# A change to a kernel

A Trainium2 kernel in Tile for eight cores. Each change is traced through the code before it is run; then its result is given, and at the end why.

## The inputs

From the reference program:

~~~python
kernel_name = 'mk_decoder_postln_d1_seqx_r4_c6a8c0'
~~~

The reference program's inputs, by name, type and shape, before any split over the cores:

~~~text
x: bfloat16 [16, 128, 256]
ctx_1024: bfloat16 [16, 128, 256]
L0_attn_w_q: bfloat16 [256, 1024]
L0_attn_w_k: bfloat16 [256, 1024]
L0_attn_w_v: bfloat16 [256, 1024]
L0_attn_w_o: bfloat16 [1024, 256]
L0_xattn_Wq: bfloat16 [256, 1024]
L0_xattn_Wk: bfloat16 [256, 1024]
L0_xattn_Wv: bfloat16 [256, 1024]
L0_xattn_Wo: bfloat16 [1024, 256]
L0_ffn_router_kernel_DE: bfloat16 [256, 8]
L0_ffn_kernel_gating_EDF: bfloat16 [8, 256, 512]
L0_ffn_kernel_up_EDF: bfloat16 [8, 256, 512]
L0_ffn_kernel_down_EFD: bfloat16 [8, 512, 256]
~~~

## The kernel

This version passes the check below. Lines that stand in the diff are not repeated here, as marked.

~~~python
import ml_dtypes
import numpy as np
from concourse import mybir
from concourse.libnrt import get_dma_mask_from_physical, logical_to_physical_core_id, PhysicalAddress
BF = mybir.dt.bfloat16
HF = mybir.dt.float16
F32 = mybir.dt.float32
ALU = mybir.AluOpType
# ... lines 9 to 14 stand in the diff
    pos = np.arange(128)
    cls = (pos // 64) * 4 + pos % 4
    ok = (cls[:, None] // 4 == cls[None] // 4) | (cls[:, None] % 4 == cls[None] % 4)
    onehot = (np.arange(8)[:, None] == cls[None]).astype(np.float32)
    dis = np.zeros((8, 128), np.float32)
    for c in range(8):
        rep = np.where(cls == c)[0][0]
        dis[c] = np.where(ok[rep], 0.0, -BIG)
    ident = np.eye(128, dtype=np.float32)
    nm = np.zeros((128, 128), np.float32)
    ma = np.zeros((128, 128), np.float32)
    sel = np.zeros((128, 8, 128), np.float32)
    for base in (0, 64):
        nm[:, base + 16 : base + 24] = dis.T
        ma[base + 16 : base + 24] = dis
        for p in range(8):
            sel[base + p, p] = -1.0
            sel[base + 16 : base + 24, p] = onehot
    head = np.concatenate([ident, nm, ma], axis=1)
    return head.astype(ml_dtypes.bfloat16), sel.reshape(128, 1024).astype(ml_dtypes.bfloat16)
def kernel(tc, ins, outs):
    nc = tc.nc
    out = outs[0]
    head_np, sel_np = _consts()
    head_d = nc.inline_tensor(head_np, name="c_head")
    sel_d = nc.inline_tensor(sel_np, name="c_sel")
# ... lines 41 to 51 stand in the diff
        sel = pool.tile([128, 8, 128], BF, name="sel")
        wq = pool.tile([128, 2, 1024], BF, name="wq")
        wk = pool.tile([128, 2, 1024], BF, name="wk")
        wv = pool.tile([128, 2, 1024], BF, name="wv")
        wo = pool.tile([128, 8, 256], BF, name="wo")
        xwq = pool.tile([128, 2, 1024], BF, name="xwq")
        xwk = pool.tile([128, 2, 1024], BF, name="xwk")
        xwv = pool.tile([128, 2, 1024], BF, name="xwv")
        xwo = pool.tile([128, 8, 256], BF, name="xwo")
        wr = pool.tile([128, 2, 8], BF, name="wr")
        wg = [pool.tile([128, 2, 512], BF, name=f"wg{e}") for e in range(8)]
        wu = [pool.tile([128, 2, 512], BF, name=f"wu{e}") for e in range(8)]
        wd = [pool.tile([128, 4, 256], BF, name=f"wd{e}") for e in range(8)]
        def kview(name, h=None):
            a = ins[name]
            a = a[:, :] if h is None else a[:, h * 512 : (h + 1) * 512]
            return a.rearrange("(k p) n -> p k n", p=128)
        nc.sync.dma_start(out=x_sb[:], in_=ins["x"][:, :, :].rearrange("b t d -> t b d"))
        nc.scalar.dma_start(out=head[:], in_=head_d[:])
        for h in range(2):
            s = slice(h * 512, (h + 1) * 512)
            nc.sync.dma_start(out=wq[:, :, s], in_=kview("L0_attn_w_q", h))
            nc.sync.dma_start(out=wk[:, :, s], in_=kview("L0_attn_w_k", h))
            if h == 0:
                nc.sync.dma_start(out=sel[:], in_=sel_d[:].rearrange("p (a b) -> p a b", a=8))
            nc.sync.dma_start(out=wv[:, :, s], in_=kview("L0_attn_w_v", h))
        nc.sync.dma_start(out=c_sb[:], in_=ins["ctx_1024"][:, :, :].rearrange("b t d -> t b d"))
        nc.sync.dma_start(out=wo[:], in_=ins["L0_attn_w_o"][:, :].rearrange("(c p) n -> p c n", p=128))
        nc.sync.dma_start(out=xwk[:], in_=kview("L0_xattn_Wk"))
        nc.sync.dma_start(out=xwq[:], in_=kview("L0_xattn_Wq"))
        nc.sync.dma_start(out=xwv[:], in_=kview("L0_xattn_Wv"))
        nc.sync.dma_start(out=xwo[:], in_=ins["L0_xattn_Wo"][:, :].rearrange("(c p) n -> p c n", p=128))
        nc.sync.dma_start(out=wr[:], in_=ins["L0_ffn_router_kernel_DE"][:, :].rearrange("(k p) n -> p k n", p=128))
        for e in range(8):
            nc.sync.dma_start(out=wg[e][:], in_=ins["L0_ffn_kernel_gating_EDF"][e, :, :].rearrange("(k p) n -> p k n", p=128))
            nc.sync.dma_start(out=wu[e][:], in_=ins["L0_ffn_kernel_up_EDF"][e, :, :].rearrange("(k p) n -> p k n", p=128))
            nc.sync.dma_start(out=wd[e][:], in_=ins["L0_ffn_kernel_down_EFD"][e, :, :].rearrange("(c p) n -> p c n", p=128))
        identb = head[:, 0:128]
        nm0 = head[:, 128:256]
        ma = head[:, 256:384]
        identh = pool.tile([128, 128], HF, name="identh")
        nc.vector.tensor_copy(identh[:], identb)
        half = pool.tile([128, 1], F32, name="half")
        nc.gpsimd.memset(half[:], -0.5)
        nms = {}
        for a in range(2):
            for b in range(2):
                for g in range(2):
                    t = pool.tile([128, 128], BF, name=f"nm{a}{b}{g}")
                    nms[a, b, g] = t
                    if a == 0:
                        nc.gpsimd.tensor_copy(t[:], nm0)
                    else:
                        nc.gpsimd.memset(t[:], 0.0)
        every = pool.tile([128, 2, 7, 256], BF, name="every")
# ... lines 107 to 117 stand in the diff
        for a in range(2):
            nc.gpsimd.memset(va[a][:, :, :, 64:65], 1.0)
        srcT = [pool.tile([128, 2, 256], BF, name=f"srcT{a}") for a in range(2)]
        o_sb = {}
        oT = {}
        for a in range(2):
# ... lines 124 to 130 stand in the diff
        x2h = [pool.tile([128, 256], HF, name=f"x2h{b}") for b in range(2)]
        x2l = [pool.tile([128, 256], HF, name=f"x2l{b}") for b in range(2)]
        x2T = [pool.tile([128, 2, 2, 128], HF, name=f"x2T{b}") for b in range(2)]
# ... lines 134 to 401 stand in the diff
                rank = arm.logical % 8
                root = logical_to_physical_core_id(arm.logical - rank, arm.node_id_4)
                if rank:
                    pa = PhysicalAddress.from_phys(root, node_id=arm.node_id_4)
                    for b in range(2):
                        cc.remote_dma(
                            every[:, b, rank - 1, :], mine[b][:], remote_sem=cc.sems[b],
                            pid=pa.pnc, routing_id=pa.rid,
                            dma_engine_mask=get_dma_mask_from_physical(me, root),
                        )
                else:
                    cc.wait_entry_barrier(synchronizes=[every[:]])
                    total = 0
                    for r in range(1, 8):
                        p = logical_to_physical_core_id(arm.logical + r, arm.node_id_4)
                        total += bin(get_dma_mask_from_physical(p, int(arm) % 128)).count("1")
                    for b in range(2):
                        cc.wait_inc(cc.sems[b], total, acquire=[every[:, b]])
        for b in range(2):
            nc.sync.dma_start(out=out[b, :, :], in_=mine[b][:])
        for b in range(2):
            nc.sync.dma_start(
                out=out[:, :, :].rearrange("(r b) t d -> b t r d", b=2)[b, :, 1:8, :], in_=every[:, b],
            )
~~~

## The check

Each version is built for the chip and then run in the instruction-level simulator with its race detector on. The run must end, and the outputs must be finite and agree with the reference within bounds. A version can fail by a data race, a semaphore race, a deadlock, NaN or inf, wrong values, a read of memory that it has not written, or a refusal by the build. The simulator fills memory that was never written with NaN and refuses most reads of bytes that still belong to an earlier tile. Tile gives a tile its slot at its first write; tiles of one tag take their slots in the order in which the code first writes them, while other ready work may be reordered; a deadlock over slots is found when the kernel is built. The race detector takes semaphore waits and drains, with what follows from them, as order. Queue order serves between TensorE's matmuls and transposes, except in the row-tile case below; on another engine it does not order a compute instruction's write after an earlier compute instruction's read, whatever the distance. It also counts as data races, when nothing orders them, two engines on one PSUM bank and 32-partition quadrant, reads included; two matmuls from different row tiles of one tiling mode into one bank and quadrant; and two Pool instructions in which different Q7 cores both read or both write the same 16 partitions, the cores being counted from each operand's start partition. A wait on an engine's compute instruction covers its earlier compute instructions. Most reads of SBUF or PSUM bytes last written under another tensor's name are refused, padding included.

## Change 1, to the kernel above

~~~diff
--- before.py
+++ after.py
@@ -9,6 +9,41 @@
 ACTF = mybir.ActivationFunctionType
 BIG = 1.0e30
 SHARD = ("core_a", "core_b", "hbm")
+ORDER = """
+tin 0@P0; tinE 0@D; Q 2@P0; Q 0@P1; QE 2@A; K 0 0@P2; QE 0@A; K 0 2@P0; KE 0 0@A; KE 0 2@A; V 0 0 0@P1;
+S 0 1 0@P02; VE 0 0 0@A; Q 6@P3; M 0 1 0 1@D; Q 4@P1; M 0 1 0 0@D; QE 6@A; K 0 6@P2; QE 4@A; T 0 1 0@P0;
+K 0 4@P3; KE 0 6@A; TE 0 1 0@D; V 0 1 1@P0; KE 0 4@A; S 0 0 0@P21; VE 0 1 1@A; S 0 0 1@P34; M 0 0 0 1@D;
+S 0 1 1@P05; M 0 0 1 1@D; V 0 1 0@P1; M 0 1 1 0@D; ST 0 1 0@P46; VE 0 1 0@A; M 0 1 1 1@D; tin 1@P0;
+X 0 1 0 0@A; M 0 0 0 0@D; T 0 1 1@P5; V 0 0 1@P1; X 0 1 0 1@A; TE 0 1 1@D; tinE 1@D; T 0 0 0@P2;
+ST 0 1 1@P54; VE 0 0 1@A; TE 0 0 0@D; M 0 0 1 0@D; ST 0 0 0@P20; X 0 1 1 0@A; T 0 0 1@P3; X 0 1 1 1@A;
+AV 0 1 0@P16; TE 0 0 1@D; K 1 4@P5; X 0 0 0 0@A; N 0 1 0@D; AV 0 1 1@P43; X 0 0 0 1@A; ST 0 0 1@P27;
+KE 1 4@A; N 0 1 1@D; AV 0 0 0@P16; X 0 0 1 1@A; OT 0 1 0@P5; N 0 0 0@D; X 0 0 1 0@A; OT 0 1 1@P3; K 1 6@P7;
+OTE 0 1 1@A; AV 0 0 1@P24; OTE 0 1 0@D; KE 1 6@A; OT 0 0 0@P3; N 0 0 1@D; O 0 1@P5; OTE 0 0 0@A; OT 0 0 1@P2;
+LN 0 1@D; K 1 0@P4; OTE 0 0 1@A; V 1 0 1@P3; KE 1 0@A; PW 0 1@G; O 0 0@P2; VE 1 0 1@A; HI 0 1@D; LO 0 1@A;
+X1T 1@P3; K 1 2@P4; LN 0 0@D; X1E 1@A; LOS 0 1@G; XQ 1 0@P3; KE 1 2@A; PW 0 0@G; XQ 1 4@P5; XQE 1 0@A;
+HI 0 0@D; V 1 1 0@P4; XQE 1 4@A; X1T 0@P3; LO 0 0@A; S 1 1 0@P71; VE 1 1 0@D; S 1 1 1@P56; X1E 0@A;
+LOS 0 0@D; V 1 0 0@P2; M 1 1 1 0@D; XQ 0 0@P3; VE 1 0 0@A; M 1 1 0 1@D; V 1 1 1@P5; XQE 0 0@A; M 1 1 1 1@D;
+XQ 0 4@P1; VE 1 1 1@A; M 1 1 0 0@D; S 1 0 0@P32; XQE 0 4@A; T 1 1 1@P5; M 1 0 0 1@D; T 1 1 0@P7; TE 1 1 1@A;
+S 1 0 1@P16; TE 1 1 0@A; M 1 0 0 0@D; ST 1 1 1@P54; ST 1 1 0@P27; M 1 0 1 1@D; X 1 1 1 0@A; T 1 0 0@P3;
+X 1 1 1 1@A; M 1 0 1 0@D; X 1 1 0 1@A; TE 1 0 0@D; AV 1 1 1@P46; T 1 0 1@P3; X 1 1 0 0@A; ST 1 0 0@P15;
+N 1 1 1@D; TE 1 0 1@A; AV 1 1 0@P27; X 1 0 0 1@A; ST 1 0 1@P30; N 1 1 0@D; X 1 0 0 0@A; OT 1 1 1@P5;
+X 1 0 1 0@A; AV 1 0 0@P14; OTE 1 1 1@D; X 1 0 1 1@A; OT 1 1 0@P2; N 1 0 0@D; OTE 1 1 0@A; AV 1 0 1@P05;
+O 1 1@P2; N 1 0 1@D; OT 1 0 1@P0; LN 1 1@D; OT 1 0 0@P5; OTE 1 0 1@A; OTE 1 0 0@D; PW 1 1@G; O 1 0@P5;
+HI 1 1@D; LO 1 1@A; X2T 1 0@P0; LN 1 0@D; Y 1@P1; LOS 1 1@G; X2E 1 0@A; GG 1 4@P0; PW 1 0@G; GG 1 2@P2;
+SI 1 4@A; HI 1 0@D; X2T 1 1@P4; GG 1 0@P3; SI 1 2@A; X2E 1 1@D; LO 1 0@A; GG 1 5@P0; SI 1 0@A; R 1@P2;
+LOS 1 0@D; GG 1 1@P5; SI 1 5@A; R1 1@D; X2T 0 1@P3; GG 1 3@P4; SI 1 1@A; X2E 0 1@D; R2 1@A; X2T 0 0@P3;
+GG 1 7@P5; SI 1 3@A; X2E 0 0@D; R2b 1@D; GG 0 1@P3; SI 1 7@A; R 0@P4; GG 0 5@P2; SI 0 1@A; R1 0@D; R3 1@A;
+GG 0 7@P5; SI 0 5@A; R3b 1@D; GG 0 6@P4; R2 0@A; SI 0 7@A; R2b 0@D; WR 1 1@P2; SI 0 6@A; WR 1 0@P3;
+GG 0 2@P5; WRE 1 1@D; WRE 1 0@A; GG 0 4@P4; SI 0 2@A; XW 1 2@D; XW 1 3@G; GG 0 0@P2; XW 1 0@D; R3 0@A;
+SI 0 4@A; XW 1 1@D; XW 1 6@G; GU 1 0@P5; XW 1 7@D; SI 0 0@A; XW 1 5@D; GU 1 1@P4; R3b 0@D; GU 1 5@P2;
+XW 1 4@D; MU 1 1@D; WR 0 0@P3; GU 1 4@P0; WRE 0 0@A; MU 1 5@D; GU 1 2@P4; XW 0 1@G; XW 0 0@D; GG 0 3@P2;
+XW 0 3@D; MU 1 2@D; GU 0 0@P3; SI 0 3@A; XW 0 2@D; GU 0 1@P7; MU 0 0@D; GU 0 2@P2; MU 1 4@D; DD 1 2@P;
+MU 1 0@D; DD 1 4@P; MU 0 2@D; DD 1 1@P; MU 0 1@D; GU 1 3@P5; WR 0 1@P2; MU 1 3@D; GU 0 3@P7; WRE 0 1@A;
+GU 1 7@P0; MU 0 3@D; XW 0 7@G; DD 1 3@P; XW 0 4@D; XW 0 6@D; GG 1 6@P7; XW 0 5@D; MU 1 7@D; GU 0 7@P2;
+SI 1 6@A; GU 0 5@P5; MU 0 7@D; GU 1 6@P7; MU 0 5@D; GU 0 4@P2; MU 1 6@D; GU 0 6@P5; MU 0 4@D; DD 1 6@P;
+MU 0 6@D; DD 1 7@P; Y 0@P2; DD 0 7@P; DD 0 2@P; DD 0 3@P; DD 0 6@P; DD 0 5@P; DD 0 1@P; DD 0 4@P; DD 0 0@P;
+DD 1 5@P; FL 0@D; DD 1 0@P; FP 0@G; FL 1@D; FM 0@D; FP 1@G; FM 1@D;
+"""
 def input_shard_spec():
     return {"x": (SHARD, None, None), "ctx_1024": (SHARD, None, None)}
 def _consts():
@@ -41,11 +76,8 @@
     import contextlib
     with contextlib.ExitStack() as st:
         pool = st.enter_context(tc.sbuf_pool(name="main", bufs=1))
-        work = st.enter_context(tc.sbuf_pool(name="work", bufs=3))
-        psF = st.enter_context(tc.psum_pool(name="psF", bufs=7))
-        psY = st.enter_context(tc.psum_pool(name="psY", bufs=1))
-        def bank(shape, dt=F32):
-            return psF.tile(shape, dt, name="bank")
+        ring = st.enter_context(tc.sbuf_pool(name="ring", bufs=1))
+        psF = st.enter_context(tc.psum_pool(name="psF", bufs=1))
         x_sb = pool.tile([128, 2, 256], BF, name="x_sb")
         c_sb = pool.tile([128, 2, 256], BF, name="c_sb")
         head = pool.tile([128, 384], BF, name="head")
@@ -107,11 +139,13 @@
         nc.gpsimd.memset(every[:], 0.0)
         warm = pool.tile([128, 512], BF, name="warm")
         nc.vector.memset(warm[:], 0.0)
-        def evac(dst, src, dve=False):
-            if dve:
+        def evac(eng, dst, src):
+            if eng == "D":
                 nc.vector.tensor_copy(dst, src)
             else:
                 nc.scalar.copy(dst, src)
+        def two(eng):
+            return nc.vector if eng == "D" else nc.gpsimd
         qT = [pool.tile([128, 8, 256], HF, name=f"qT{a}") for a in range(2)]
         kT = [pool.tile([128, 8, 256], HF, name=f"kT{a}") for a in range(2)]
         va = [pool.tile([128, 2, 16, 65], HF, name=f"va{a}") for a in range(2)]
@@ -124,7 +158,6 @@
             for b in range(2):
                 o_sb[a, b] = pool.tile([128, 8, 2, 64], HF, name=f"osb{a}{b}")
                 oT[a, b] = pool.tile([128, 8, 128], HF, name=f"oT{a}{b}")
-        x1f = [pool.tile([128, 256], F32, name=f"x1f{b}") for b in range(2)]
         x1h = [pool.tile([128, 256], HF, name=f"x1h{b}") for b in range(2)]
         x1l = [pool.tile([128, 256], HF, name=f"x1l{b}") for b in range(2)]
         x1T = [pool.tile([128, 2, 128], HF, name=f"x1T{b}") for b in range(2)]
@@ -134,268 +167,292 @@
         w8 = [pool.tile([128, 8], BF, name=f"w8{b}") for b in range(2)]
         wrep = [pool.tile([128, 8, 128], BF, name=f"wrep{b}") for b in range(2)]
         mine = [pool.tile([128, 256], BF, name=f"mine{b}") for b in range(2)]
-        Wq, Wk, Wv, Wo = (wq, xwq), (wk, xwk), (wv, xwv), (wo, xwo)
-        mts, pts, keep = {}, {}, {}
-        def tin(a, src):
-            ps = bank([128, 2, 2, 128], BF)
-            for k in range(2):
-                for b in range(2):
-                    nc.tensor.transpose(ps[:, k, b, :], src[:, b, k * 128 : (k + 1) * 128], identb)
-            nc.vector.tensor_copy(srcT[a][:], ps[:].rearrange("p k b t -> p k (b t)"))
-        def proj(dst, w, a, c, dve=False):
-            ps = bank([128, 2, 256])
-            for j in range(2):
+        Wk, Wv, Wo = (wk, xwk), (wv, xwv), (wo, xwo)
+        hi = (x1h, x2h)
+        lo = (x1l, x2l)
+        srcs = (x_sb, c_sb)
+        ps = {}
+        sb = {}
+        count = {}
+        def fresh(shape, dt, kind):
+            n = count[kind] = count.get(kind, -1) + 1
+            if kind in ("sg", "hT", "xw"):
+                n %= 8
+                return ring.tile(shape, dt, name=f"{kind}{n}")
+            return pool.tile(shape, dt, name=f"{kind}{n}")
+        class Ops:
+            def tin(self, bk, eng, a):
+                p = ps["tin", a] = bk([128, 2, 2, 128], BF)
+                for k in range(2):
+                    for b in range(2):
+                        nc.tensor.transpose(p[:, k, b, :], srcs[a][:, b, k * 128 : (k + 1) * 128], identb)
+            def tinE(self, bk, eng, a):
+                evac(eng, srcT[a][:], ps["tin", a][:].rearrange("p k b t -> p k (b t)"))
+            def proj(self, bk, w, a, c):
+                p = bk([128, 2, 256])
+                for j in range(2):
+                    for k in range(2):
+                        nc.tensor.matmul(
+                            p[:, j, :], w[:, k, (c + j) * 128 : (c + j + 1) * 128], srcT[a][:, k, :],
+                            start=(k == 0), stop=(k == 1),
+                        )
+                return p
+            def Q(self, bk, eng, c):
+                ps["q", c] = self.proj(bk, wq, 0, c)
+            def QE(self, bk, eng, c):
+                evac(eng, qT[0][:, c : c + 2, :], ps["q", c][:])
+            def K(self, bk, eng, a, c):
+                ps["k", a, c] = self.proj(bk, Wk[a], a, c)
+            def KE(self, bk, eng, a, c):
+                evac(eng, kT[a][:, c : c + 2, :], ps["k", a, c][:])
+            def V(self, bk, eng, a, b, h):
+                p = ps["v", a, b, h] = bk([128, 8, 64])
                 for k in range(2):
                     nc.tensor.matmul(
-                        ps[:, j, :], w[:, k, (c + j) * 128 : (c + j + 1) * 128], srcT[a][:, k, :],
-                        start=(k == 0), stop=(k == 1),
+                        p[:].rearrange("p a b -> p (a b)"), srcT[a][:, k, b * 128 : (b + 1) * 128],
+                        Wv[a][:, k, h * 512 : (h + 1) * 512], start=(k == 0), stop=(k == 1),
                     )
-            evac(dst[:, c : c + 2, :], ps[:], dve)
-        def Q(c, dve=False):
-            proj(qT[0], wq, 0, c, dve)
-        def K(a, c, dve=False):
-            proj(kT[a], Wk[a], a, c, dve)
-        def XQ(b, c, dve=False):
-            ps = bank([128, 4, 128])
-            for j in range(4):
+            def VE(self, bk, eng, a, b, h):
+                evac(eng, va[a][:, b, h * 8 : (h + 1) * 8, 0:64], ps["v", a, b, h][:])
+            def X1T(self, bk, eng, b):
+                p = ps["x1", b] = bk([128, 2, 128], HF)
                 for k in range(2):
-                    nc.tensor.matmul(
-                        ps[:, j, :], xwq[:, k, (c + j) * 128 : (c + j + 1) * 128], x1T[b][:, k, :],
-                        start=(k == 0), stop=(k == 1),
-                    )
-            evac(qT[1][:, c : c + 4, b * 128 : (b + 1) * 128], ps[:], dve)
-        def V(a, b, h, dve=False):
-            ps = bank([128, 8, 64])
-            for k in range(2):
-                nc.tensor.matmul(
-                    ps[:].rearrange("p a b -> p (a b)"), srcT[a][:, k, b * 128 : (b + 1) * 128],
-                    Wv[a][:, k, h * 512 : (h + 1) * 512], start=(k == 0), stop=(k == 1),
-                )
-            evac(va[a][:, b, h * 8 : (h + 1) * 8, 0:64], ps[:], dve)
-        def S(a, b, g):
-            ts = slice(b * 128, (b + 1) * 128)
-            nm = nms[a, b, g]
-            pss = [bank([128, 4, 128]) for _ in range(2)]
-            if a == 0:
-                for par in range(2):
-                    r = slice(par * 64, par * 64 + 64)
-                    nc.tensor.matmul(pss[par][:], ma[r, :], sel[r, 0:4, :], start=True, stop=False)
-            for j in range(4):
-                for par in range(2):
-                    r = slice(par * 64, par * 64 + 64)
-                    nc.tensor.matmul(
-                        pss[par][:, j, :], qT[a][r, g * 4 + j, ts], kT[a][r, g * 4 + j, ts],
-                        start=(a == 1), stop=(a == 1 or j == 3),
-                    )
-            for par in range(2):
-                nc.vector.tensor_reduce(
-                    nm[:, par * 64 + g * 4 : par * 64 + g * 4 + 4], pss[par][:],
-                    axis=mybir.AxisListType.X, op=ALU.max,
-                )
-        def T(a, b, g):
-            pt = bank([128, 128], BF)
-            nc.tensor.transpose(pt[:], nms[a, b, g][:], identb)
-            mt = work.tile([128, 128], BF, name="mt")
-            nc.vector.tensor_copy(mt[:], pt[:])
-            mts[a, b, g] = mt
-        def ST(a, b, g):
-            ts = slice(b * 128, (b + 1) * 128)
-            mt = mts[a, b, g]
-            pss = [bank([128, 4, 128]) for _ in range(2)]
-            for j in range(4):
-                for acc in range(2):
+                    nc.tensor.transpose(p[:, k, :], x1h[b][:, k * 128 : (k + 1) * 128], identh[:])
+            def X1E(self, bk, eng, b):
+                evac(eng, x1T[b][:], ps["x1", b][:])
+            def XQ(self, bk, eng, b, c):
+                p = ps["xq", b, c] = bk([128, 4, 128])
+                for j in range(4):
+                    for k in range(2):
+                        nc.tensor.matmul(
+                            p[:, j, :], xwq[:, k, (c + j) * 128 : (c + j + 1) * 128], x1T[b][:, k, :],
+                            start=(k == 0), stop=(k == 1),
+                        )
+            def XQE(self, bk, eng, b, c):
+                evac(eng, qT[1][:, c : c + 4, b * 128 : (b + 1) * 128], ps["xq", b, c][:])
+            def S(self, bk, eng, a, b, g):
+                ts = slice(b * 128, (b + 1) * 128)
+                p = ps["s", a, b, g] = [bk([128, 4, 128]) for _ in range(2)]
+                if a == 0:
                     for par in range(2):
                         r = slice(par * 64, par * 64 + 64)
-                        if acc == 0:
-                            nc.tensor.matmul(
-                                pss[par][:, j, :], kT[a][r, g * 4 + j, ts], qT[a][r, g * 4 + j, ts],
-                                start=True, stop=False,
-                            )
-                        else:
-                            nc.tensor.matmul(
-                                pss[par][:, j, :], sel[r, g * 4 + j, :], mt[r, :], start=False, stop=True,
-                            )
-            pts[a, b, g] = []
-            for par in range(2):
-                pT = work.tile([128, 4, 128], HF, name=f"pT{par}")
-                nc.scalar.activation(pT[:], pss[par][:], ACTF.Exp, scale=0.125)
-                pts[a, b, g].append(pT)
-        def AV(a, b, g):
-            pT = pts[a, b, g]
-            p1 = bank([128, 65])
-            po = bank([128, 7, 65])
-            rc = work.tile([128, 8, 1], F32, name="rc")
-            ov = o_sb[a, b][:, g * 4 : g * 4 + 4, :, :].rearrange("p j a c -> p (j a) c")
-            for h in (7, 0, 1, 2, 3, 4, 5, 6):
-                dst = po[:, h, :] if h < 7 else p1[:]
-                nc.tensor.matmul(dst, pT[h % 2][:, h // 2, :], va[a][:, b, g * 8 + h, :], start=True, stop=True)
-            nc.vector.reciprocal(rc[:, 7], p1[:, 64:65])
-            nc.vector.tensor_scalar_mul(ov[:, 7], p1[:, 0:64], rc[:, 7])
-            nc.vector.reciprocal(rc[:, 0:7], po[:, :, 64:65])
-            nc.vector.tensor_tensor(
-                ov[:, 0:7], po[:, :, 0:64], rc[:, 0:7].broadcast_to([128, 7, 64]), op=ALU.mult,
-            )
-        def OT(a, b, g, dve=False):
-            ps = bank([128, 4, 128], HF)
-            for j in range(4):
-                nc.tensor.transpose(
-                    ps[:, j, :], o_sb[a, b][:, g * 4 + j, :, :].rearrange("p a c -> p (a c)"), identh[:]
-                )
-            evac(oT[a, b][:, g * 4 : g * 4 + 4, :], ps[:], dve)
-        def stats(xr):
-            bs = work.tile([128, 6], F32, name="bs")
-            nc.vector.bn_stats(bs[:], xr)
-            mv = work.tile([128, 2], F32, name="mv")
-            nc.vector.bn_aggr(mv[:], bs[:])
-            ve = work.tile([128, 1], F32, name="ve")
-            nc.vector.tensor_scalar_add(ve[:], mv[:, 1:2], 1e-5)
-            rs = work.tile([128, 1], F32, name="rs")
-            nc.gpsimd.tensor_tensor(rs[:], ve[:], half[:], op=ALU.pow)
-            return mv, rs
-        def O(a, b):
-            ps = bank([128, 256])
-            if a == 0:
-                nc.tensor.matmul(ps[:], identb, x_sb[:, b, :], start=True, stop=False)
-            else:
-                nc.tensor.matmul(ps[:], identh[:], x1h[b][:], start=True, stop=False)
-                nc.tensor.matmul(ps[:], identh[:], x1l[b][:], start=False, stop=False)
-            for c in range(8):
-                nc.tensor.matmul(ps[:], oT[a, b][:, c, :], Wo[a][:, c, :], start=False, stop=(c == 7))
-            mv, rs = stats(ps[:])
-            hi = (x1h, x2h)[a][b]
-            nc.vector.tensor_scalar(hi[:], ps[:], mv[:, 0:1], rs[:], op0=ALU.subtract, op1=ALU.mult)
-            nb = work.tile([128, 1], F32, name="nb")
-            nc.vector.scalar_tensor_tensor(nb[:], mv[:, 0:1], -1.0, rs[:], op0=ALU.mult, op1=ALU.mult)
-            keep[a, b] = (ps, rs, nb)
-        def LO(a, b):
-            ps, rs, nb = keep[a, b]
-            xf = work.tile([128, 256], F32, name="xf")
-            nc.scalar.activation(xf[:], ps[:], ACTF.Identity, scale=rs[:], bias=nb[:])
-            hi = (x1h, x2h)[a][b]
-            lo = (x1l, x2l)[a][b]
-            eng = nc.gpsimd if a == 0 else nc.vector
-            eng.tensor_tensor(lo[:], xf[:], hi[:], op=ALU.subtract)
-        def X1T(b):
-            ps = bank([128, 2, 128], HF)
-            for k in range(2):
-                nc.tensor.transpose(ps[:, k, :], x1h[b][:, k * 128 : (k + 1) * 128], identh[:])
-            nc.vector.tensor_copy(x1T[b][:], ps[:])
-        def X2T(b, i):
-            ps = bank([128, 2, 128], HF)
-            src = (x2h, x2l)[i][b]
-            for k in range(2):
-                nc.tensor.transpose(ps[:, k, :], src[:, k * 128 : (k + 1) * 128], identh[:])
-            evac(x2T[b][:, i], ps[:], i == 0)
-        def R(b):
-            pl = bank([128, 8])
-            n = 0
-            for i in range(2):
+                        nc.tensor.matmul(p[par][:], ma[r, :], sel[r, 0:4, :], start=True, stop=False)
+                for j in range(4):
+                    for par in range(2):
+                        r = slice(par * 64, par * 64 + 64)
+                        nc.tensor.matmul(
+                            p[par][:, j, :], qT[a][r, g * 4 + j, ts], kT[a][r, g * 4 + j, ts],
+                            start=(a == 1), stop=(a == 1 or j == 3),
+                        )
+            def M(self, bk, eng, a, b, g, par):
+                nc.vector.tensor_reduce(
+                    nms[a, b, g][:, par * 64 + g * 4 : par * 64 + g * 4 + 4], ps["s", a, b, g][par][:],
+                    axis=mybir.AxisListType.X, op=ALU.max,
+                )
+            def T(self, bk, eng, a, b, g):
+                p = ps["t", a, b, g] = bk([128, 128], BF)
+                nc.tensor.transpose(p[:], nms[a, b, g][:], identb)
+            def TE(self, bk, eng, a, b, g):
+                mt = sb["mt", a, b, g] = fresh([128, 128], BF, "mt")
+                evac(eng, mt[:], ps["t", a, b, g][:])
+            def ST(self, bk, eng, a, b, g):
+                ts = slice(b * 128, (b + 1) * 128)
+                mt = sb["mt", a, b, g]
+                p = ps["st", a, b, g] = [bk([128, 4, 128]) for _ in range(2)]
+                for j in range(4):
+                    for acc in range(2):
+                        for par in range(2):
+                            r = slice(par * 64, par * 64 + 64)
+                            if acc == 0:
+                                nc.tensor.matmul(
+                                    p[par][:, j, :], kT[a][r, g * 4 + j, ts], qT[a][r, g * 4 + j, ts],
+                                    start=True, stop=False,
+                                )
+                            else:
+                                nc.tensor.matmul(
+                                    p[par][:, j, :], sel[r, g * 4 + j, :], mt[r, :], start=False, stop=True,
+                                )
+            def X(self, bk, eng, a, b, g, par):
+                pT = sb["p", a, b, g, par] = fresh([128, 4, 128], HF, "pT")
+                nc.scalar.activation(pT[:], ps["st", a, b, g][par][:], ACTF.Exp, scale=0.125)
+            def AV(self, bk, eng, a, b, g):
+                p1 = bk([128, 65])
+                po = bk([128, 7, 65])
+                ps["av", a, b, g] = (p1, po)
+                for h in (7, 0, 1, 2, 3, 4, 5, 6):
+                    nc.tensor.matmul(
+                        po[:, h, :] if h < 7 else p1[:], sb["p", a, b, g, h % 2][:, h // 2, :],
+                        va[a][:, b, g * 8 + h, :], start=True, stop=True,
+                    )
+            def N(self, bk, eng, a, b, g):
+                p1, po = ps["av", a, b, g]
+                rc = fresh([128, 8, 1], F32, "rc")
+                ov = o_sb[a, b][:, g * 4 : g * 4 + 4, :, :].rearrange("p j a c -> p (j a) c")
+                nc.vector.reciprocal(rc[:, 7], p1[:, 64:65])
+                nc.vector.reciprocal(rc[:, 0:7], po[:, :, 64:65])
+                nc.vector.tensor_scalar_mul(ov[:, 7], p1[:, 0:64], rc[:, 7])
+                nc.vector.tensor_tensor(
+                    ov[:, 0:7], po[:, :, 0:64], rc[:, 0:7].broadcast_to([128, 7, 64]), op=ALU.mult,
+                )
+            def OT(self, bk, eng, a, b, g):
+                p = ps["ot", a, b, g] = bk([128, 4, 128], HF)
+                for j in range(4):
+                    nc.tensor.transpose(
+                        p[:, j, :], o_sb[a, b][:, g * 4 + j, :, :].rearrange("p a c -> p (a c)"), identh[:]
+                    )
+            def OTE(self, bk, eng, a, b, g):
+                evac(eng, oT[a, b][:, g * 4 : g * 4 + 4, :], ps["ot", a, b, g][:])
+            def O(self, bk, eng, a, b):
+                p = ps["o", a, b] = bk([128, 256])
+                if a == 0:
+                    nc.tensor.matmul(p[:], identb, x_sb[:, b, :], start=True, stop=False)
+                else:
+                    nc.tensor.matmul(p[:], identh[:], x1h[b][:], start=True, stop=False)
+                    nc.tensor.matmul(p[:], identh[:], x1l[b][:], start=False, stop=False)
+                for c in range(8):
+                    nc.tensor.matmul(p[:], oT[a, b][:, c, :], Wo[a][:, c, :], start=False, stop=(c == 7))
+            def stats(self, key, x):
+                bs = fresh([128, 6], F32, "bs")
+                nc.vector.bn_stats(bs[:], x)
+                mv = sb["mv", key] = fresh([128, 2], F32, "mv")
+                nc.vector.bn_aggr(mv[:], bs[:])
+                ve = sb["ve", key] = fresh([128, 1], F32, "ve")
+                nc.vector.tensor_scalar_add(ve[:], mv[:, 1:2], 1e-5)
+            def rstd(self, key):
+                rs = sb["rs", key] = fresh([128, 1], F32, "rs")
+                nc.gpsimd.tensor_tensor(rs[:], sb["ve", key][:], half[:], op=ALU.pow)
+            def LN(self, bk, eng, a, b):
+                self.stats((a, b), ps["o", a, b][:])
+            def PW(self, bk, eng, a, b):
+                self.rstd((a, b))
+            def HI(self, bk, eng, a, b):
+                mv, rs = sb["mv", (a, b)], sb["rs", (a, b)]
+                nc.vector.tensor_scalar(
+                    hi[a][b][:], ps["o", a, b][:], mv[:, 0:1], rs[:], op0=ALU.subtract, op1=ALU.mult
+                )
+                nb = sb["nb", a, b] = fresh([128, 1], F32, "nb")
+                nc.vector.scalar_tensor_tensor(nb[:], mv[:, 0:1], -1.0, rs[:], op0=ALU.mult, op1=ALU.mult)
+            def LO(self, bk, eng, a, b):
+                xf = sb["xf", a, b] = fresh([128, 256], F32, "xf")
+                nc.scalar.activation(
+                    xf[:], ps["o", a, b][:], ACTF.Identity, scale=sb["rs", (a, b)][:], bias=sb["nb", a, b][:]
+                )
+            def LOS(self, bk, eng, a, b):
+                two(eng).tensor_tensor(lo[a][b][:], sb["xf", a, b][:], hi[a][b][:], op=ALU.subtract)
+            def X2T(self, bk, eng, b, i):
+                p = ps["x2", b, i] = bk([128, 2, 128], HF)
+                src = (x2h, x2l)[i][b]
                 for k in range(2):
-                    nc.tensor.matmul(pl[:], x2T[b][:, i, k, :], wr[:, k, :], start=(n == 0), stop=(n == 3))
-                    n += 1
-            lg = work.tile([128, 8], F32, name="lg")
-            nc.vector.tensor_copy(lg[:], pl[:])
-            m8 = work.tile([128, 8], F32, name="m8")
-            nc.vector.max(m8[:], lg[:])
-            ngm = work.tile([128, 1], F32, name="ngm")
-            nc.vector.tensor_scalar_mul(ngm[:], m8[:, 0:1], -0.5)
-            keep["r", b] = (lg, m8, ngm)
-        def R2(b):
-            lg, m8, ngm = keep["r", b]
-            th = work.tile([128, 8], F32, name="th")
-            nc.scalar.activation(th[:], m8[:], ACTF.Tanh, scale=0.5, bias=ngm[:])
-            om = work.tile([128, 8], F32, name="om")
-            nc.vector.tensor_scalar(om[:], th[:], -1.0, 1.0, op0=ALU.mult, op1=ALU.add)
-            nc.vector.reciprocal(om[:], om[:])
-            pr = work.tile([128, 8], F32, name="pr")
-            se = work.tile([128, 1], F32, name="se")
-            nc.vector.scalar_tensor_tensor(pr[:], th[:], 1.0, om[:], op0=ALU.add, op1=ALU.mult, accum_out=se[:])
-            nc.vector.reciprocal(se[:], se[:])
-            z = work.tile([128, 1], F32, name="z")
-            nc.vector.tensor_scalar(z[:], pr[:, 1:2], -1.0, 1.0, op0=ALU.mult, op1=ALU.add)
-            nc.vector.tensor_tensor(z[:], z[:], se[:], op=ALU.mult)
-            keep["z", b] = z
-        def R3(b):
-            lg, m8, ngm = keep["r", b]
-            tw = work.tile([128, 1], F32, name="tw")
-            nc.scalar.activation(tw[:], keep["z", b][:], ACTF.Tanh, scale=0.5)
-            w2 = work.tile([128, 1], F32, name="w2")
-            nc.vector.tensor_scalar(w2[:], tw[:], -0.5, 0.5, op0=ALU.mult, op1=ALU.add)
-            wa = work.tile([128, 8], F32, name="wa")
-            wb = work.tile([128, 8], F32, name="wb")
-            nc.vector.tensor_scalar(wa[:], lg[:], m8[:, 0:1], tw[:], op0=ALU.is_ge, op1=ALU.mult)
-            nc.vector.tensor_scalar(wb[:], lg[:], m8[:, 1:2], w2[:], op0=ALU.is_ge, op1=ALU.mult)
-            nc.vector.tensor_tensor(w8[b][:], wa[:], wb[:], op=ALU.add)
-        def WR(b):
-            for h in range(2):
-                ps = bank([128, 4, 128])
+                    nc.tensor.transpose(p[:, k, :], src[:, k * 128 : (k + 1) * 128], identh[:])
+            def X2E(self, bk, eng, b, i):
+                evac(eng, x2T[b][:, i], ps["x2", b, i][:])
+            def R(self, bk, eng, b):
+                pl = ps["r", b] = bk([128, 8])
+                n = 0
+                for i in range(2):
+                    for k in range(2):
+                        nc.tensor.matmul(pl[:], x2T[b][:, i, k, :], wr[:, k, :], start=(n == 0), stop=(n == 3))
+                        n += 1
+            def R1(self, bk, eng, b):
+                lg = sb["lg", b] = fresh([128, 8], F32, "lg")
+                nc.vector.tensor_copy(lg[:], ps["r", b][:])
+                m8 = sb["m8", b] = fresh([128, 8], F32, "m8")
+                nc.vector.max(m8[:], lg[:])
+                ngm = sb["ngm", b] = fresh([128, 1], F32, "ngm")
+                nc.vector.tensor_scalar_mul(ngm[:], m8[:, 0:1], -0.5)
+            def R2(self, bk, eng, b):
+                th = sb["th", b] = fresh([128, 8], F32, "th")
+                nc.scalar.activation(th[:], sb["m8", b][:], ACTF.Tanh, scale=0.5, bias=sb["ngm", b][:])
+            def R2b(self, bk, eng, b):
+                th = sb["th", b]
+                om = fresh([128, 8], F32, "om")
+                nc.vector.tensor_scalar(om[:], th[:], -1.0, 1.0, op0=ALU.mult, op1=ALU.add)
+                nc.vector.reciprocal(om[:], om[:])
+                pr = fresh([128, 8], F32, "pr")
+                se = fresh([128, 1], F32, "se")
+                nc.vector.scalar_tensor_tensor(pr[:], th[:], 1.0, om[:], op0=ALU.add, op1=ALU.mult, accum_out=se[:])
+                nc.vector.reciprocal(se[:], se[:])
+                z = sb["z", b] = fresh([128, 1], F32, "z")
+                nc.vector.tensor_scalar(z[:], pr[:, 1:2], -1.0, 1.0, op0=ALU.mult, op1=ALU.add)
+                nc.vector.tensor_tensor(z[:], z[:], se[:], op=ALU.mult)
+            def R3(self, bk, eng, b):
+                tw = sb["tw", b] = fresh([128, 1], F32, "tw")
+                nc.scalar.activation(tw[:], sb["z", b][:], ACTF.Tanh, scale=0.5)
+            def R3b(self, bk, eng, b):
+                lg, m8, tw = sb["lg", b], sb["m8", b], sb["tw", b]
+                w2 = fresh([128, 1], F32, "w2")
+                nc.vector.tensor_scalar(w2[:], tw[:], -0.5, 0.5, op0=ALU.mult, op1=ALU.add)
+                wa = fresh([128, 8], F32, "wa")
+                wb = fresh([128, 8], F32, "wb")
+                nc.vector.tensor_scalar(wa[:], lg[:], m8[:, 0:1], tw[:], op0=ALU.is_ge, op1=ALU.mult)
+                nc.vector.tensor_scalar(wb[:], lg[:], m8[:, 1:2], w2[:], op0=ALU.is_ge, op1=ALU.mult)
+                nc.vector.tensor_tensor(w8[b][:], wa[:], wb[:], op=ALU.add)
+            def WR(self, bk, eng, b, h):
+                p = ps["wr", b, h] = bk([128, 4, 128])
                 for j in range(4):
                     e = h * 4 + j
                     nc.tensor.matmul(
-                        ps[:, j, :], w8[b][:, e : e + 1].broadcast_to([128, 128]), identb, start=True, stop=True,
+                        p[:, j, :], w8[b][:, e : e + 1].broadcast_to([128, 128]), identb, start=True, stop=True,
                     )
-                nc.scalar.copy(wrep[b][:, h * 4 : h * 4 + 4, :], ps[:])
-        hts = {}
-        ys = {}
-        def G(b, e):
-            xw = work.tile([128, 2, 128], HF, name=f"xw{e % 2}")
-            eng = nc.vector if e < 2 else nc.gpsimd
-            for k in range(2):
-                eng.tensor_tensor(xw[:, k, :], x2T[b][:, 0, k, :], wrep[b][:, e, :], op=ALU.mult)
-            pg = bank([128, 4, 128])
-            pu = bank([128, 4, 128])
-            for ps, w in ((pg, wg[e]), (pu, wu[e])):
+            def WRE(self, bk, eng, b, h):
+                evac(eng, wrep[b][:, h * 4 : h * 4 + 4, :], ps["wr", b, h][:])
+            def XW(self, bk, eng, b, e):
+                xw = sb["xw", b, e] = fresh([128, 2, 128], HF, "xw")
+                two(eng).tensor_tensor(
+                    xw[:], x2T[b][:, 0], wrep[b][:, e : e + 1, :].broadcast_to([128, 2, 128]), op=ALU.mult
+                )
+            def up(self, bk, w, x):
+                p = bk([128, 4, 128])
                 for f in range(4):
                     for k in range(2):
                         nc.tensor.matmul(
-                            ps[:, f, :], w[:, k, f * 128 : (f + 1) * 128],
-                            x2T[b][:, 0, k, :] if ps is pg else xw[:, k, :],
-                            start=(k == 0), stop=(k == 1),
+                            p[:, f, :], w[:, k, f * 128 : (f + 1) * 128], x[:, k, :], start=(k == 0), stop=(k == 1),
                         )
-            sg = work.tile([128, 4, 128], BF, name="sg")
-            nc.scalar.activation(sg[:], pg[:], ACTF.Silu)
-            hT = work.tile([128, 4, 128], BF, name="hT")
-            nc.vector.tensor_tensor(hT[:], sg[:], pu[:], op=ALU.mult)
-            hts[b, e] = hT
-        def D(b, e):
-            if e == 0:
-                ys[b] = psY.tile([128, 256], F32, name="y")
-                nc.tensor.matmul(ys[b][:], identh[:], x2h[b][:], start=True, stop=False)
-            for c in range(4):
-                nc.tensor.matmul(
-                    ys[b][:], hts[b, e][:, c, :], wd[e][:, c, :], start=False, stop=(e == 7 and c == 3)
-                )
-        def F(b):
-            mv, rs = stats(ys[b][:])
-            nc.vector.tensor_scalar(mine[b][:], ys[b][:], mv[:, 0:1], rs[:], op0=ALU.subtract, op1=ALU.mult)
-        with tc.manual_schedule(engines={mybir.EngineType.PE, mybir.EngineType.Activation}):
-            wps = bank([128, 512])
-            for _ in range(10):
+                return p
+            def GG(self, bk, eng, b, e):
+                ps["g", b, e] = self.up(bk, wg[e], x2T[b][:, 0])
+            def SI(self, bk, eng, b, e):
+                sg = sb["sg", b, e] = fresh([128, 4, 128], BF, "sg")
+                nc.scalar.activation(sg[:], ps["g", b, e][:], ACTF.Silu)
+            def GU(self, bk, eng, b, e):
+                ps["u", b, e] = self.up(bk, wu[e], sb["xw", b, e])
+            def MU(self, bk, eng, b, e):
+                hT = sb["h", b, e] = fresh([128, 4, 128], BF, "hT")
+                nc.vector.tensor_tensor(hT[:], sb["sg", b, e][:], ps["u", b, e][:], op=ALU.mult)
+            def Y(self, bk, eng, b):
+                ps["y", b] = bk([128, 256])
+                sb["n", b] = 0
+                nc.tensor.matmul(ps["y", b][:], identh[:], x2h[b][:], start=True, stop=False)
+            def DD(self, bk, eng, b, e):
+                for c in range(4):
+                    sb["n", b] += 1
+                    nc.tensor.matmul(
+                        ps["y", b][:], sb["h", b, e][:, c, :], wd[e][:, c, :], start=False, stop=(sb["n", b] == 32)
+                    )
+            def FL(self, bk, eng, b):
+                self.stats(("f", b), ps["y", b][:])
+            def FP(self, bk, eng, b):
+                self.rstd(("f", b))
+            def FM(self, bk, eng, b):
+                mv, rs = sb["mv", ("f", b)], sb["rs", ("f", b)]
+                nc.vector.tensor_scalar(
+                    mine[b][:], ps["y", b][:], mv[:, 0:1], rs[:], op0=ALU.subtract, op1=ALU.mult
+                )
+        E = mybir.EngineType
+        with tc.manual_schedule(engines={E.PE, E.Activation, E.DVE, E.Pool}):
+            wps = psF.tile([128, 512], F32, name="bank0")
+            for _ in range(6):
                 nc.tensor.matmul(wps[:], warm[:, 0:128], warm[:], start=True, stop=True)
-            tin(0, x_sb)
-            Q(0); K(0, 0, True); Q(2); K(0, 2, True)
-            S(0, 0, 0); V(0, 0, 0); V(0, 1, 0)
-            Q(4); T(0, 0, 0); K(0, 4)
-            ST(0, 0, 0)
-            Q(6); K(0, 6)
-            S(0, 0, 1); V(0, 0, 1); AV(0, 0, 0); V(0, 1, 1)
-            S(0, 1, 0); T(0, 0, 1); ST(0, 0, 1); OT(0, 0, 0)
-            tin(1, c_sb)
-            T(0, 1, 0); S(0, 1, 1); AV(0, 0, 1); ST(0, 1, 0); K(1, 0); OT(0, 0, 1)
-            T(0, 1, 1); AV(0, 1, 0); O(0, 0); ST(0, 1, 1); K(1, 2); OT(0, 1, 0)
-            K(1, 4); K(1, 6); X1T(0); AV(0, 1, 1); LO(0, 0); V(1, 0, 0); XQ(0, 0); OT(0, 1, 1); XQ(0, 4)
-            S(1, 0, 0); O(0, 1); V(1, 0, 1)
-            S(1, 0, 1); T(1, 0, 0); ST(1, 0, 0); X1T(1); LO(0, 1); V(1, 1, 0)
-            T(1, 0, 1); ST(1, 0, 1); XQ(1, 0); AV(1, 0, 0); XQ(1, 4); S(1, 1, 0); OT(1, 0, 0); AV(1, 0, 1); V(1, 1, 1)
-            T(1, 1, 0); S(1, 1, 1); OT(1, 0, 1); ST(1, 1, 0); O(1, 0)
-            T(1, 1, 1); AV(1, 1, 0); ST(1, 1, 1); X2T(0, 0); LO(1, 0); OT(1, 1, 0); AV(1, 1, 1)
-            X2T(0, 1); R(0); OT(1, 1, 1); R2(0); O(1, 1); R3(0); WR(0)
-            G(0, 0); G(0, 1); X2T(1, 0); LO(1, 1); G(0, 2); D(0, 0); X2T(1, 1); R(1); R2(1); G(0, 3); D(0, 1); R3(1)
-            G(0, 4); D(0, 2); WR(1); G(0, 5); D(0, 3); G(0, 6); D(0, 4); G(0, 7); D(0, 5)
-            G(1, 0); D(0, 6); G(1, 1); D(0, 7); F(0); G(1, 2); D(1, 0)
-            for e in range(3, 8):
-                G(1, e); D(1, e - 2)
-            D(1, 6); D(1, 7); F(1)
+            every_op = Ops()
+            for item in ORDER.replace("\n", " ").split(";"):
+                if not item.strip():
+                    continue
+                call, where = item.strip().split("@")
+                name, *args = call.split()
+                banks = list(where[1:])
+                def bk(shape, dt=F32, banks=banks):
+                    return psF.tile(shape, dt, name=f"bank{banks.pop(0)}")
+                getattr(every_op, name)(bk, where[0], *map(int, args))
         with tc.collective(replica_groups=[list(range(8))], shared_outs=[every[:]], sems=2) as cc:
             for arm in tc.SwitchCoreId([mybir.EngineType.Pool]):
                 me = int(arm) % 128
~~~

### Trace

1. Hunks in order.
 - `ORDER`: a text list of operations, each with an engine letter and, where it allocates a PSUM tile, bank digits.
 - Pools: `work`, `psF` (7 bufs) and `psY` give way to `ring` (SBUF, bufs=1) and `psF` (bufs=1).
 - `evac` takes an engine letter; `two` is new.
 - `x1f` is dropped.
 - Functions become methods of `Ops`, split into PE parts and evacuations. `fresh` gives tiles names by a counter; sg, hT and xw wrap modulo 8 in `ring`.
 - `manual_schedule` now covers PE, Activation, DVE and Pool. Warm-up matmuls drop from 10 to 6. A loop parses `ORDER`, and `bk` allocates `bank{digit}`.
 - The collective and its semaphores are untouched.

2. PSUM space. Digits 0 to 7 name eight tags of at most 2 KiB (`[128, 4, 128]` F32 = 2048 bytes), bufs=1, so eight banks exactly. `po` is 7*65*4 = 1820 bytes. This fits.

3. SBUF space. Weights: six at 4096, two at 4096, wr 32, and 24 expert tiles at 2048, together 81,952 bytes. The other fixed tiles (sel, head, qT, kT, va, o_sb, oT, every, wrep and so on) add about 71,000. New tiles: pT 16*1024, mt 8*256, xf 4*1024, sg 8*1024, hT 8*1024, xw 8*512, together 43,008. The sum is about 196,000 bytes, with small padded statistics on top, against about 212,992 usable as the Trainium skill gives it (208 KiB). The gap exceeds 10 KiB, so no refusal is seen here.

4. Is any bank rewritten before its old reader is listed? First trips: `tin 0@P0` is read by `tinE 0@D` and only then comes `Q 2@P0`; `QE 2@A` precedes `K 0 2@P0`; `KE 0 2@A` and `KE 0 0@A` precede `S 0 1 0@P02`. M with par=1 frees bank 2 before `K 0 6@P2`, and M with par=0 frees bank 0 before `T 0 1 0@P0`. Middle: `S 1 1 0@P71` takes bank 7 (freed by `KE 1 6`) and bank 1 (freed by `N 0 0 0`); `S 1 1 1@P56` takes bank 5 after `XQE 1 4` and bank 6 after `N 0 0 0`. Late: `Y 1@P1` follows `N 1 0 0`, which freed bank 1, and the list gives bank 1 to nothing after that. On this sample every bank's reader is listed first.

5. Data order in attention. `S 0 0 1` needs q and k chunks 4 to 7: `QE 6`, `QE 4`, `KE 0 6` and `KE 0 4` come before it. `T 0 0 0` follows both `M 0 0 0 1` and `M 0 0 0 0`. `AV 0 1 0` follows `X 0 1 0 0`, `X 0 1 0 1` and `VE 0 1 0`. These close.

6. Engine legality. `@G` operations: PW and FP read SBUF `ve` and `half`; LOS reads `xf` and `hi`; XW reads `x2T` and `wrep`. None names PSUM, which GpSimd cannot access. N's single PSUM tensor is `po`, with rc in SBUF; MU takes sg from SBUF and one PSUM tile. The rule of at most one PSUM tensor input for VectorE holds.

7. Ring for sg. The lines are `n = count[kind] = count.get(kind, -1) + 1`, then `n %= 8`, then `ring.tile(shape, dt, name=f"{kind}{n}")`. The writer is SI, `nc.scalar.activation(sg[:], ...)`; the only reader is MU, `nc.vector.tensor_tensor(hT[:], sb["sg", b, e][:], ...)`. Question: does a ninth SI come before the first tile's MU? The SI items of `ORDER`, counted:
 - SI 1 4 -> sg0
 - SI 1 2 -> sg1
 - SI 1 0 -> sg2
 - SI 1 5 -> sg3
 - SI 1 1 -> sg4
 - SI 1 3 -> sg5
 - SI 1 7 -> sg6
 - SI 0 1 -> sg7
 - SI 0 5 -> n=8, 8 % 8 = 0 -> sg0

 The first MU in the list is `MU 1 1@D`, well after `SI 0 5@A`; by then SI 0 7, 0 6, 0 2, 0 4 and 0 0 are listed too, 14 in all. So eight tiles are live when the ninth is requested. The pool has bufs=1 and each name is its own tag, so `SI 0 5` needs the slot of (1,4), held until `MU 1 4@D`.

8. Can `MU 1 4` run without `SI 0 5` having finished? That would turn the overcommit into a mere stall.
 - MU 1 4 reads `ps["u", 1, 4]`, written by `GU 1 4@P0`, which reads `sb["xw", 1, 4]` from `XW 1 4@D`.
 - PE order is fixed by `manual_schedule`. `GU 1 4` comes after `WR 1 1@P2`. The tile before that in bank 2 is `GG 0 5@P2`, and its reader is `SI 0 5@A`. So `WR 1 1` cannot get bank 2 until `SI 0 5` has run.
 - Cycle: SI 0 5 -> MU 1 4 -> GU 1 4 -> WR 1 1 -> SI 0 5.

9. Does the cycle survive without the bank argument? On DVE, `XW 1 2@D` precedes `MU 1 4@D`. It reads `wrep[1][:, 2:3, :]`, written by `WRE 1 0@A` (h=0 covers experts 0 to 3). `WRE 1 0` stands behind `SI 0 5` on Activation, whose order is also fixed. Under that fixed order a stalled SI 0 5 holds WRE 1 0, hence XW 1 2, hence MU 1 4. This is a second, independent cycle. Reordering cannot break it, as all four engines are under the manual order.

10. Could the ninth tile simply overwrite the first? Tile gives a slot at first write, and only from a released tile; release depends on every accessor, MU 1 4 among them. So it waits, rather than corrupting (1,4) or reading foreign bytes.

11. Remaining rings. xw: the first eight XW items are 1 2, 1 3, 1 0, 1 1, 1 6, 1 7, 1 5, 1 4, filling slots 0 to 7. The ninth, `XW 0 1@G`, takes slot 0, whose reader `GU 1 2@P4` is listed just before it, so that closes. `XW 0 0@D` takes slot 1 of (1,3), whose reader `GU 1 3@P5` is listed much later, after `MU 1 1@D` and others; this is a similar overcommit. DVE would stall at XW 0 0 while `GU 1 3` stands in PE order behind `GU 0 0@P3`, which reads that very XW 0 0: another cycle, met later than the sg one.

12. Weighing. Banks, space, operands and attention order closed where traced. The sg ring of eight is asked for a ninth tile while all eight await MUs that depend on work queued behind the blocked SI. That is certain on every schedule and needs no data. Slot deadlocks are found when the kernel is built, so nothing later (NaN, wrong values, races) is reached. The forecast is a deadlock at `SI 0 5`, with a second one in xw behind it.

Verdict before the run: it deadlocks (chance of passing: 4 in 100).

### Result

The version deadlocked.

~~~text
concourse.bass_interp.DeadlockException: Deadlock detected!
Tile sg0_1151 (needed by I-1152, InstActivation from kernel.py::416) is waiting for a slot of tag 'sg0' (without tag= or offset=, a tile's tag is its name) of pool 'ring' (bufs=1); all of that tag's slots are held by sg0_1009.
Tile bank2_1183 (needed by I-1184, InstMatmult from kernel.py::394) is waiting for a slot of tag 'bank2' (without tag= or offset=, a tile's tag is its name) of pool 'psF' (bufs=1); all of that tag's slots are held by bank2_1123.
If the tiles on a line above must be live at the same time, raise bufs= for their tag or give some of them another tag.
Core 0, ins I-1170, InstActivation from kernel.py::365 deadlocked waiting for instruction I-1152, InstActivation from kernel.py::416 to start in instruction I-1170
Core 0, ins I-1172, InstActivation from kernel.py::416 deadlocked waiting for instruction I-1170, InstActivation from kernel.py::365 to start in instruction I-1172
Core 0, ins I-1174, InstTensorScalarPtr from kernel.py::369 deadlocked waiting for instruction I-1170, InstActivation from kernel.py::365 to complete in instruction I-1174
Core 0, ins I-1175, InstReciprocal from kernel.py::370 deadlocked waiting for instruction I-1174, InstTensorScalarPtr from kernel.py::369 to complete in instruction I-1175
Core 0, ins I-1178, InstTensorScalarPtr from kernel.py::373 deadlocked waiting for instruction I-1175, InstReciprocal from kernel.py::370 to complete in instruction I-1178
Core 0, ins I-1178, InstTensorScalarPtr from kernel.py::373 deadlocked waiting for instruction I-1170, InstActivation from kernel.py::365 to complete in instruction I-1178
Core 0, ins I-1179, InstReciprocal from kernel.py::374 deadlocked waiting for instruction I-1178, InstTensorScalarPtr from kernel.py::373 to complete in instruction I-1179
[cut]
~~~

## Trying a fix

Steps 7 to 9 found it: sg0_1151, needed by I-1152, is SI 0 5; sg0_1009 is SI 1 4's tile, and bank2_1183 is WR 1 1 waiting on GG 0 5's bank2_1123. Step 11's xw ring and hT, whose MU 0 3 awaits DD 1 5, share the slip.

~~~diff
--- before.py
+++ after.py
@@ -178,5 +178,5 @@
             n = count[kind] = count.get(kind, -1) + 1
             if kind in ("sg", "hT", "xw"):
-                n %= 8
+                n %= 16
                 return ring.tile(shape, dt, name=f"{kind}{n}")
             return pool.tile(shape, dt, name=f"{kind}{n}")
@@ -418,5 +418,5 @@
                 ps["u", b, e] = self.up(bk, wu[e], sb["xw", b, e])
             def MU(self, bk, eng, b, e):
-                hT = sb["h", b, e] = fresh([128, 4, 128], BF, "hT")
+                hT = sb["h", b, e] = sb["sg", b, e]
                 nc.vector.tensor_tensor(hT[:], sb["sg", b, e][:], ps["u", b, e][:], op=ALU.mult)
             def Y(self, bk, eng, b):
~~~

Sixteen sg and sixteen xw names cover all sixteen SI and XW items, so none waits for a slot. MU writes over its own sg tile, same shape and dtype, and DD reads that, so no hT slot exists. SBUF grows by only 4096 bytes, to about 202,000 of about 212,800. Recounted late banks each have their reader listed first. Left-out allocations and a hidden race or value fault remain the risk. Chance of passing: 87 in 100.

The patched version passed the check.

The run confirms that these two edits together clear the build's slot deadlock, and no further fault shows in the check; the patched version was not run on a chip. It cures the fault without an added wait. It gives up slot reuse for sg and xw and a separate hT tile, so each sg slot stays held until DD reads it. The xw and hT shares were not tested alone.

## Why change 1 failed

The rule: a tag with bufs=1 has one slot, and its next tile waits until every use of the held tile is over. Under a fixed engine order, that use must not depend on work queued behind the wait.

Before the change `G` took `sg` from `work` with bufs=3, and the multiply that reads it stood in the same call. No list could put eight SI items ahead of their first MU.

On a chip. The build stops while the instructions are being ordered, so no program exists and nothing reaches a chip.

The trace in hindsight. The forecast was right. Step 7 decided it by counting SI items to the ninth; step 8 gave the bank 2 link, which the message confirms.

Step 6 has one false phrase: "N's single PSUM tensor is `po`". N also reads `p1`; its instructions take one PSUM tile each, so the legality conclusion stands.

Step 11's xw cycle, at `XW 0 0@D` against `GU 1 3@P5`, follows from the list but was never run alone; the patched version has no slot reuse there.

Step 11 left hT out. The tenth MU, `MU 0 3`, takes `hT1`, held for `DD 1 5`, which stands in PE order after `DD 0 3`, the reader of MU 0 3's result. The patched version removes that ring by writing over the sg tile.

To carry over. When a hand-written schedule rotates tiles through a fixed number of one-slot tags, walk the list and count first writes against last readers for every ring; a reuse listed before the old tile's last reader deadlocks when that reader depends on work queued behind the reuse.
